# A change to a kernel

A Trainium2 kernel in raw Bass. Each change is traced through the code before it is run; then its result is given, and at the end why.

## The inputs

From the reference program:

~~~python
kernel_name = 'mk_vit_tower_d2_tok_img1024_r4_b76f5e'
~~~

The reference program's inputs, by name, type and shape:

~~~text
x: float32 [64, 3, 96, 96]
L0_tok_W_lin: float32 [256, 768]
L0_tok_b_lin: float32 [256]
L0_tok_class_token: float32 [1, 1, 256]
L0_tok_position_embeddings: float32 [1, 37, 256]
L0_attn_W_up: float32 [256, 256]
L0_attn_b_up: float32 [256]
L0_attn_conv_w: float32 [128, 3]
L0_attn_conv_b: float32 [128]
L0_attn_W_delta: float32 [128, 128]
L0_attn_b_delta: float32 [128]
L0_attn_W_B: float32 [128, 64]
L0_attn_b_B: float32 [64]
L0_attn_W_C: float32 [128, 64]
L0_attn_b_C: float32 [64]
L0_attn_A_log: float32 [128, 64]
L0_attn_D_skip: float32 [128]
L0_attn_W_down: float32 [128, 256]
L0_attn_b_down: float32 [256]
L0_ffn_gate_weight: float32 [8, 256]
L0_ffn_gate_bias: float32 [8]
L0_ffn_up_weights: float32 [8, 128, 256]
L0_ffn_down_weights: float32 [8, 256, 128]
L0_ffn_shared_up_weight: float32 [512, 256]
L0_ffn_shared_down_weight: float32 [256, 512]
L1_attn_W_dq: float32 [256, 64]
L1_attn_W_uq: float32 [64, 256]
L1_attn_W_dkv: float32 [256, 64]
L1_attn_W_uk: float32 [64, 256]
L1_attn_W_uv: float32 [64, 256]
L1_attn_W_o: float32 [256, 256]
L1_ffn_Wr: float32 [256, 8]
L1_ffn_br: float32 [8]
L1_ffn_W1: float32 [8, 256, 512]
L1_ffn_b1: float32 [8, 512]
L1_ffn_W2: float32 [8, 512, 256]
L1_ffn_b2: float32 [8, 256]
~~~

## The kernel

This version passes the check below. Parts that the changes do not touch are left out, as marked.

~~~python
from contextlib import ExitStack
import concourse.bass as bass
from concourse import mybir
P = 128
NI, L = 64, 37
NP = L - 1
T = NI * L
IC = 8
CH = IC * L
NCH = NI // IC
D, HALVES = 256, 2
FK = 6
N = 64
NQ = 4
QI = NI // NQ
QT = QI * L
PAIRS = NI // 2
# ... lines 18 to 20 left out
BLK = 4
NBLK = (L - 1) // BLK
SLOTS = 2 * BLK
# ... lines 24 to 26 left out
THALF = (L + 1) // 2
# ... lines 28 to 36 left out
HEADS, DK = 16, 16
# ... lines 38 to 43 left out
ST = T // P + E8
assert ST % 4 == 2 and ST * P >= (T + E8 * (P - 1)) // P * P
ROW = 2 * D + 2
NR = 5
NOBODY = 1 << 30
F32, BF16, I32 = mybir.dt.float32, mybir.dt.bfloat16, mybir.dt.int32
# ... lines 50 to 52 left out
ds = bass.ds
# ... lines 54 to 58 left out
         ("before", P), ("not_first", E8 * TT), ("tile_ends", TT), ("one8", E8), ("slot_tile", ST),
# ... lines 60 to 75 left out
def bc(ap, axis, n):
    ap = ap.unsqueeze(axis)
    shape = list(ap.shape)
    shape[axis] = n
    return ap.broadcast_to(shape)
def build(nc, small, dense, patches, w_lin, a_rows, up0, dn0, w1, w2, b1, b2, gates_dram, slots,
          rows_dram, delta_dram, h_dram, gate_dram, out):
    with ExitStack() as ctx:
        def sb(name, shape, dt=F32):
            return ctx.enter_context(nc.sbuf_tensor(name, shape, dt))
        def sem(name):
            return ctx.enter_context(nc.semaphore(name))
        RING = SLOTS * STEP
        REST = 16608
        mem = sb("mem", [P, RING + REST])
        AREA = 30720
        def at(off, words, dt=F32):
            v = mem[:, off:off + words]
            return v if dt == F32 else v.bitcast(dt)
        def home(off, words, dt=F32):
            assert off + words <= REST
# ... lines 97 to 103 stand in the diff
        gbc = gflat.rearrange("p (a e t) -> p a e t", a=2, e=E8)
        sq = home(14336, 2 * HALVES * CH).rearrange("p (j k t) -> p j k t", j=2, k=HALVES)
        rstd = home(15520, 2 * CH).rearrange("p (j t) -> p j t", j=2)
        wd = at(29952, NDENSE)
# ... lines 108 to 121 left out
        def carve(words, dt=F32):
            v = area[:, a_off[0]:a_off[0] + words]
# ... lines 124 to 149 stand in the diff
        delta_in = [home(4096 + n * 1024, 1024, BF16).rearrange("p (g t) -> p g t", g=P // 8) for n in range(2)]
        dx_in = [home(6144 + n * 1280, 1024, BF16).rearrange("p (m x n) -> p m x n", m=GROUPS, x=4)
# ... lines 152 to 162 stand in the diff
        sright1 = at(18752, T)
        a_off[0] = 0
        up0s = carve(2 * 1536).rearrange("p (k n) -> p k n", k=2)
        dn0s = carve(12 * D).rearrange("p (j n) -> p j n", j=12)
# ... lines 167 to 212 left out
        ps = ctx.enter_context(nc.psum_tensor("ps", [P, 8, 512], F32))
        def S(name):
            o, w = AT[name]
            return sm[:, o:o + w]
        def W(name):
            o, w = WAT[name]
            return wd[:, o:o + w]
# ... lines 220 to 233 left out
        LN = {n: sem(f"ln_{n}") for n in ("mean", "centered", "squared", "var", "logvar", "rstd", "normed")}
        LN_FROM = {"scan": 0, "moe0": NCH, "attn": 2 * NCH, "moe1": 3 * NCH}
        up_ps, up_left, up_right = sem("up_ps"), sem("up_left"), sem("up_right")
# ... lines 237 to 243 stand in the diff
        h_out, gate_out, kept_back = sem("h_out"), sem("gate_out"), sem("kept_back")
# ... lines 245 to 265 left out
        empty_set, empty_out, bias_in = sem("empty_set"), sem("empty_out"), sem("bias_in")
# ... lines 267 to 334 left out
        def act_rstd(act, s, c, j, bank):
            act.wait_ge(LN["var"], LN_FROM[s] + c + 1)
            act.wait_ge(LN["normed"], LN_FROM[s] + c + 1)
            nc.scalar.activation(rstd[:, j, :], ps[:, bank, 0:CH], ACT.Ln,
                                 bias=S("eps")).then_inc(LN["logvar"], 1)
            act.wait_ge(LN["logvar"], LN_FROM[s] + c + 3)
            nc.scalar.activation(rstd[:, j, :], rstd[:, j, :], ACT.Exp,
                                 scale=-0.5).then_inc(LN["rstd"], 1)
# ... lines 343 to 348 left out
        def dve_scale(dve, s, c, j):
            dve.wait_ge(LN["rstd"], LN_FROM[s] + c + 1)
            dve.wait_ge(LN["centered"], LN_FROM[s] + c + 3)
            nc.vector.tensor_tensor(xn[:, :, ds(c * CH, CH)], xn[:, :, ds(c * CH, CH)],
                                    bc(rstd[:, j, :], 1, HALVES),
                                    ALU.mult).then_inc(LN["normed"], 1)
        def staged(eng, step, lag):
            first = lag + lag % 2
            for k in range(first):
                step(k, k % 2, lambda d: k >= d)
            with eng.Fori(first // 2, NCH // 2) as i:
                for j in range(2):
# ... lines 361 to 366 stand in the diff
            cols = logit_cols(c)
            n = CH + (TP - T if isinstance(c, int) and c == NCH - 1 else 0)
            pe.wait_ge(LN["normed"], LN_FROM[ln] + c + 3)
# ... lines 370 to 448 left out
            def step(c, cj, on):
                if not on(0):
                    return
                n = pieces(c, nt)
                for j in range(n + 2):
                    if on(1) and j == 5:
                        norm_mean(c - 1)
                    if on(1) and j == 8:
                        pe_var(pe, ln, c - 1, 1 - cj, 0)
                    if j < n:
                        g, b = piece(c, j, nt)
                        pe.wait_ge(s["relu"], g + 1)
                        pe_up(up_w, j * P, ds(c * CH, CH), 5 + b).then_inc(s["up"], 1)
                    if j == 0:
                        pe.wait_ge(s["h"], c + 1)
                    if j >= 2:
                        g, b = piece(c, j - 2, nt)
                        pe.wait_ge(s["hid"], g + 4)
                        for m in range(HALVES):
                            mm = nc.tensor.matmul(ps[:, 1 + 2 * cj + m, 0:CH],
                                                  dn_w[:, j - 2, m * P:(m + 1) * P], hid2[:, b, :],
                                                  start=(j == 2 and n == nt), stop=(j == n + 1),
                                                  skip_group_check=True)
                mm.then_inc(s["down"], 1)
# ... lines 473 to 479 left out
            def step(c, cj, on):
                if not on(0):
                    return
                n = pieces(c, nt)
                for j in range(n):
                    g, b = piece(c, j, nt)
                    act.wait_ge(s["up"], g + 1)
                    act.wait_ge(s["hid"], g + 1)
                    nc.scalar.activation(hid[:, b, :], ps[:, 5 + b, 0:CH],
                                         ACT.Relu).then_inc(s["relu"], 1)
                    if on(1) and j == 6:
                        act_square(act, ln, c - 1, 1 - cj)
                if on(1):
                    act_rstd(act, ln, c - 1, 1 - cj, 0)
# ... lines 494 to 497 left out
            def step(c, cj, on):
                if not on(0):
                    dve_center(dve, ln, c - 1, 0)
                    dve_scale(dve, ln, c - 1, 1 - cj)
                    return
                gates_in = s["gates_in0" if cj == 0 else "gates_in1"]
                start = isinstance(c, int) and c == 0
                if start:
                    dve.wait_ge(s["gates_first"], 16)
                else:
                    dve.wait_ge(gates_in, (c - cj) * 8 + 16)
                for j in range(pieces(c, nt)):
                    if start and j == EF:
                        dve.wait_ge(gates_in, 16)
                    g, b = piece(c, j, nt)
                    dve.wait_ge(s["relu"], g + 4)
                    a = hid[:, b, :]
                    if j < E8:
                        nc.vector.tensor_tensor(hid3[:, b, :], a, gbc[:, cj, j, :],
                                                ALU.mult).then_inc(s["gate1"], 1)
                        dve.wait_ge(s["gate1"], c * E8 + j + 1)
                        factor = hid3[:, b, :]
                    else:
                        factor = a
                    nc.vector.tensor_tensor(hid2[:, b, :], a, factor, ALU.mult).then_inc(s["hid"], 1)
                    if on(1) and j == 5:
                        dve_center(dve, ln, c - 1, 0)
                if on(1):
                    dve_scale(dve, ln, c - 1, 1 - cj)
                dve.wait_ge(s["down"], c + 1)
                cs = ds(c * CH, CH)
                nc.vector.tensor_tensor(hF[:, :, cs], hF[:, :, cs], ps[:, 1 + 2 * cj:3 + 2 * cj, 0:CH],
                                        ALU.add).then_inc(s["h"], 1)
# ... lines 531 to 557 left out
        def paired(buf, c0, n):
            i, q = c0 // PAIRS, c0 % PAIRS
            return buf.rearrange("p (q i l) -> p i q l", i=2, l=L)[:, i, q:q + n, :]
        def images(buf, c0, n):
            return buf.rearrange("p (i l) -> p i l", l=L)[:, c0:c0 + n, :]
# ... lines 563 to 581 left out
        def ring_bank(at_):
# ... lines 583 to 588 stand in the diff
        def _(sp):
            for h in range(2):
                ks = slice(h * FK // 2, (h + 1) * FK // 2)
                sp.dma_start(wl[:, ks, :], w_lin[:, ks, :]).then_inc(lin_in[h], 16)
                sp.dma_start(xin[:, 0, ks, :], patches[0, :, ks, :]).then_inc(
# ... lines 594 to 602 left out
            sp.dma_start(a_abs, a_rows).then_inc(a_in, 16)
# ... lines 604 to 611 stand in the diff
            sp.dma_start(gate_dram[:, 0, :], sright).then_inc(gate_out, 16)
            sp.wait_ge(x_ready, NCH)
            sp.dma_start(gate_dram[:, 1, :], xs).then_inc(gate_out, 16)
            def store_rows(which, r, parts, piece_of):
                _, _, t0, t1 = RANGES[r]
# ... lines 617 to 624 left out
            def store_dx(r):
                store_rows(0, r, dx_part, lambda rows, k0, k1: rows[:, 0:k1 - k0, :])
            def store_delta(r):
                l0, l1, _, _ = RANGES[r]
                for i in range(2):
                    for k0, k1 in TOP_TERMS:
                        sp.dma_start(delta_dram[:, k0:k1, i, l0 * PAIRS:l1 * PAIRS],
                                     delta_part[:, 0:k1 - k0, i, l0:l1, :].rearrange("p k l q -> p k (l q)")
                                     ).then_inc(delta_out, 16)
# ... lines 634 to 640 left out
            def load_inject(t):
# ... lines 642 to 647 left out
                for x in range(8):
# ... lines 649 to 673 stand in the diff
                load_inject(t)
# ... lines 675 to 688 left out
            sp.wait_ge(read_ps, 2 * L)
# ... lines 690 to 699 stand in the diff
            sp.dma_start(b1r, b1.partition_broadcast(P)).then_inc(bias_in, 16)
# ... lines 701 to 713 left out
            for u in range(-2, 0):
                load_rows(ST // 4, u)
        @block.gpsimd
# ... lines 717 to 724 stand in the diff
            nc.gpsimd.tensor_copy(a_part[0], a_abs).then_inc(a_step, 1)
            pool.wait_ge(a_step, 1)
            nc.gpsimd.tensor_tensor(a_abs, a_abs, a_part[0], ALU.subtract).then_inc(a_step, 1)
            pool.wait_ge(a_step, 2)
            nc.gpsimd.tensor_copy(a_part[1], a_abs).then_inc(a_step, 1)
            pool.wait_ge(a_step, 3)
            nc.gpsimd.tensor_tensor(a_abs, a_abs, a_part[1], ALU.subtract).then_inc(a_step, 1)
# ... lines 732 to 742 left out
            for e in range(4):
                for i in range(2):
                    nc.gpsimd.tensor_scalar(a_stat[:, :, e, i * N:(i + 1) * N],
                                            a_term.rearrange("p (g n) -> p g n", g=P // 8),
                                            S("own_row")[:, 2 * e + i:2 * e + i + 1], None,
                                            ALU.mult).then_inc(a_ready, 1)
            pool.wait_ge(up_ps, NCH)
# ... lines 750 to 770 stand in the diff
                    pool.wait_ge(read_ps, 2 * (t - SLOTS + 1))
                for i in range(2):
                    for r in range(2):
                        w0 = (y_block(t)[1] * 2 + r) * 8
                        nc.gpsimd.tensor_scalar(
                            c_win4[:, t % SLOTS * 2 + r, :, w0:w0 + 8].rearrange(
                                "p j (x i) -> p j x i", i=2)[:, :, :, i],
                            c_all[:, r * 16:r * 16 + 16, t].rearrange("p (j x) -> p j x", j=4),
                            S("c_half")[:, i:i + 1], None, ALU.mult).then_inc(window, 1)
# ... lines 780 to 785 stand in the diff
                for cj in range(2):
                    c = i * 2 + cj
                    pool.wait_ge(k_copied, c + 1)
                    for p in range(4):
                        pool.wait_ge(scores_ps, c * 4 + p + 1)
                        for a in range(2):
                            for im in range(2):
                                t0 = (2 * p + im) * L
# ... lines 794 to 817 left out
        def _(pe):
            ln = "scan"
            def pe_embed(k, j, on):
                def products(m, start=False):
                    for f in range(FK):
# ... lines 823 to 828 left out
                        mm = nc.tensor.matmul(ps[:, 2 * j + m, 0:IC * NP],
                                              wl[:, f, m * P:(m + 1) * P], xin[:, j, f, :],
                                              start=(f == 0), stop=(f == FK - 1))
                    return mm
                if on(0):
# ... lines 834 to 840 stand in the diff
                    pe.wait_ge(consts_set, 2)
# ... lines 842 to 850 stand in the diff
                    pe.wait_ge(LN["normed"], LN_FROM[ln] + c + 3)
                    pe.wait_ge(up_right, c + 1)
                    for m in range(2):
                        for f in range(HALVES):
                            mm = nc.tensor.matmul(ps[:, 6 + m, 0:CH], w_up[:, f, m * P:(m + 1) * P],
                                                  xn[:, f, ds(c * CH, CH)],
# ... lines 857 to 875 stand in the diff
            pe.wait_ge(up_right, NCH + 1)
            for t in range(2 * THALF):
                th, half = t // 2, t % 2
                mm = nc.tensor.matmul(ps[64 * half:64 * half + 64, 4 + th // 8, th % 8 * N:th % 8 * N + N],
# ... lines 880 to 888 stand in the diff
                                      dx3[:, :, min(t, L - 1)], ident, start=True, stop=True)
# ... lines 890 to 916 left out
            def read_state(t, r):
                yb, tp = y_block(t)
# ... lines 919 to 931 left out
            def turn_y(yb):
                at_ = RING_AT["y", yb]
                pe.wait_ge(y_evicted, yb + 1)
                pe.wait_ge(taken, at_ - DECAY_BANKS + 1)
                for x in range(4):
                    mm = nc.tensor.matmul(ps[:, ring_bank(at_), 0:P], y_rows[yb % 2][:, x * P:(x + 1) * P],
                                          S("turn")[:, x * P:(x + 1) * P], start=(x == 0), stop=(x == 3))
                mm.then_inc(made, 1)
            pe.wait_ge(a_ready, 8)
# ... lines 941 to 947 stand in the diff
                                              delta_in[0][64 * r:64 * r + 64, g, :], start=True, stop=True)
# ... lines 949 to 956 stand in the diff
                        inject(t, m)
# ... lines 958 to 1149 left out
            nc.tensor.matmul(ps[:, 1, 0:TT * E8], S("before"), onehot, start=True, stop=True)
# ... lines 1151 to 1212 left out
        def _(act):
# ... lines 1214 to 1216 left out
            act.sem_inc(LN["logvar"], 2)
# ... lines 1218 to 1221 left out
            def act_embed(k, j, on):
                if on(1):
                    act_square(act, ln, k - 1, 1 - j)
                if on(2):
                    c = k - 2
                    act.wait_ge(up_ps, c + 1)
                    nc.scalar.activation(leftp[:, ds(c * IC, IC), 2:L + 2],
                                         ps[:, 6, 0:CH].rearrange("p (i l) -> p i l", i=IC),
# ... lines 1230 to 1290 stand in the diff
                nc.scalar.activation(decay_slots[b % 2][:, :, 4 * k:4 * k + 4],
                                     ps[:, ring_bank(at_), :].rearrange("p (e t) -> p t e", e=4),
                                     ACT.Exp).then_inc(taken, 1)
            def evict_rows(yb):
                act.wait_ge(read_ps, 4 * yb + 2)
                if yb >= 2:
                    act.wait_ge(made, RING_AT["y", yb - 2] + 1)
                nc.scalar.activation(y_rows[yb % 2], ps[:, Y_BANK, :], ACT.Copy).then_inc(y_evicted, 1)
# ... lines 1299 to 1304 stand in the diff
                                     ACT.Copy).then_inc(taken, 1)
            def copy_grown(t, m):
                for half in range(2):
                    act.wait_ge(grown, 4 * t + m - 1 + half + 1)
                    quad = 2 * m + half
# ... lines 1310 to 1318 stand in the diff
                for m in range(GROUPS):
# ... lines 1320 to 1325 left out
                    for b, k in quads_made(t, m) if t < L else []:
                        if k == 0:
                            act.wait_ge(read_ps, 2 * (BLK * (b - 1) + 1))
                            act.wait_ge(multed, 2 * (BLK * (b - 1) + 1))
                            act.wait_ge(seeded, 4 * (BLK * (b - 1) + 1))
# ... lines 1331 to 1336 stand in the diff
            def act_down(k, j, on):
# ... lines 1338 to 1358 left out
            def act_queries(c, cj):
                act.wait_ge(q_ps, c + 1)
                nc.scalar.activation(qT[cj], ps[:, 6:8, 0:CH], ACT.Copy,
                                     scale=DK ** -0.5).then_inc(q_copied, 1)
# ... lines 1363 to 1451 left out
        def _(dve):
# ... lines 1453 to 1459 left out
            for m in range(HALVES):
# ... lines 1461 to 1463 left out
                nc.vector.tensor_tensor(posb[:, m, 0:1], pos[:, 0:1], S("cls")[:, m:m + 1],
                                        ALU.add).then_inc(pos_ready, 1)
# ... lines 1466 to 1469 left out
            dve.sem_inc(embedded, 4)
            ln = "scan"
            dve.sem_inc(LN["centered"], 2)
# ... lines 1473 to 1478 stand in the diff
                    dve.wait_ge(embedded_ps, k + 1)
                    for m in range(HALVES):
# ... lines 1481 to 1488 stand in the diff
                    dve.wait_ge(up_left, c + 1)
                    nc.vector.tensor_scalar(cv[:, images, :], leftp[:, images, 0:L], w[:, 0:1],
                                            S("conv_b"), ALU.mult, ALU.add).then_inc(conv_step, 1)
                    for s_ in (1, 2):
                        dve.wait_ge(conv_step, c * 3 + s_)
# ... lines 1494 to 1544 stand in the diff
                if m == 0 and (t - 1) % BLK == 0:
# ... lines 1546 to 1549 left out
                nc.vector.tensor_tensor(now[:, gs], now[:, gs], before[:, gs], ALU.mult).then_inc(multed, 1)
# ... lines 1551 to 1573 left out
            for c in range(NCH):
                cs = slice(c * CH, (c + 1) * CH)
# ... lines 1576 to 1583 left out
            def dve_down(k, j, on):
                if on(0):
                    cs = ds(k * CH, CH)
# ... lines 1587 to 1805 left out
    jj, half, r, own_x, i = np.unravel_index(row, (4, 2, 2, 4, 2))
# ... lines 1807 to 1863 left out
    slots = nc.dram_tensor("slots", (ST * P, ROW), F32, kind="Internal").ap()
# ... lines 1865 to 1870 left out
    got = run_bass_kernel_spmd(nc, [arrays], core_ids=[0]).results[0]["out_h"]
    return got.reshape(NI, L, D)
~~~

## The check

Each version is built for the chip and then run in the instruction-level simulator with its race detector on. The run must end, and the outputs must be finite and agree with the reference within bounds. A version can fail by a data race, a semaphore race, a deadlock, NaN or inf, wrong values, a read of memory that it has not written, or a refusal by the build. The simulator fills memory that was never written with NaN and refuses most reads of bytes that still belong to an earlier tile. The race detector takes semaphore waits and drains, with what follows from them, as order. Queue order serves between TensorE's matmuls and transposes, except in the row-tile case below; on another engine it does not order a compute instruction's write after an earlier compute instruction's read, whatever the distance. It also counts as data races, when nothing orders them, two engines on one PSUM bank and 32-partition quadrant, reads included; two matmuls from different row tiles of one tiling mode into one bank and quadrant; and two Pool instructions in which different Q7 cores both read or both write the same 16 partitions, the cores being counted from each operand's start partition. A wait on an engine's compute instruction covers its earlier compute instructions. Most reads of SBUF or PSUM bytes last written under another tensor's name are refused, padding included.

## Change 1, to the kernel above

~~~diff
--- before.py
+++ after.py
@@ -97,7 +97,7 @@
             return at(RING + off, words, dt)
         hT = home(0, HALVES * T).rearrange("p (a i l) -> p a i l", a=HALVES, i=NI)
         hF = hT.rearrange("p a i l -> p a (i l)")
-        hT0 = at(16704, HALVES * T).rearrange("p (a i l) -> p a i l", a=HALVES, i=NI)
+        hT0 = at(16416, HALVES * T).rearrange("p (a i l) -> p a i l", a=HALVES, i=NI)
         hF0 = hT0.rearrange("p a i l -> p a (i l)")
         xn = home(4736, HALVES * TP).rearrange("p (a t) -> p a t", a=HALVES)
         gflat = home(9600, 2 * E8 * CH)
@@ -124,26 +124,28 @@
             a_off[0] += words
             assert a_off[0] <= AREA, a_off[0]
             return v if dt == F32 else v.bitcast(dt)
-        xin = at(21440, 2 * FK * IC * NP).rearrange("p (j k n) -> p j k n", j=2, k=FK)
-        wl = at(24896, FK * D).rearrange("p (k d) -> p k d", k=FK)
-        empty = at(27552, ROW)
+        xin = at(24704, 2 * FK * IC * NP).rearrange("p (j k n) -> p j k n", j=2, k=FK)
+        wl = at(28160, FK * D).rearrange("p (k d) -> p k d", k=FK)
+        empty = at(29504, ROW)
         leftp = at(0, NI * (L + 2)).rearrange("p (i l) -> p i l", i=NI)
         cv = at(2496, T).rearrange("p (i l) -> p i l", i=NI)
         cvF = cv.rearrange("p i l -> p (i l)")
         sright = at(4864, T)
         xs = at(7232, T)
-        dz = at(9600, T)
-        dx = dz
+        dx = at(9600, T)
         delta = at(11968, T)
-        a_abs = at(9600, P // 8 * N)
-        a_part = [at(10624 + k * P // 16 * N, P // 16 * N, BF16) for k in range(3)]
-        a_term = at(12160, P // 16 * N, BF16)
-        b_rest = at(0, THALF * P).rearrange("p (t n) -> p t n", t=THALF)
-        dx_rest = at(2432, THALF * P).rearrange("p (t n) -> p t n", t=THALF)
-        delta_rest = at(14336, T).rearrange("p (i l q) -> p i l q", i=2, l=L)
-        dx_part = at(16704, 3 * THALF * P // 2, BF16).rearrange("p (k t n) -> p k t n", k=3, t=THALF)
-        b_part = at(20352, 3 * THALF * P // 2, BF16).rearrange("p (k t n) -> p k t n", k=3, t=THALF)
-        delta_part = at(24000, 3 * T // 2, BF16).rearrange("p (k i l q) -> p k i l q", k=3, i=2, l=L)
+        a_abs = home(11168, P // 8 * N)
+        a_part = [home(12192 + k * P // 16 * N, P // 16 * N, BF16) for k in range(3)]
+        a_term = home(13728, P // 16 * N, BF16)
+        sig = at(14336, 4 * CH).rearrange("p (w j t) -> p w j t", w=2, j=2)
+        z_now = at(15520, 2 * CH).rearrange("p (j t) -> p j t", j=2)
+        cut_now = at(16112, CH).rearrange("p (l q) -> p l q", l=L)
+        dx_rest = [home(15584 + n * 512, 512).rearrange("p (t n) -> p t n", t=4) for n in range(2)]
+        dx_part = at(16416, 3 * THALF * P // 2, BF16).rearrange("p (k t n) -> p k t n", k=3, t=THALF)
+        b_part = at(24704, 3 * THALF * P // 2, BF16).rearrange("p (k t n) -> p k t n", k=3, t=THALF)
+        b_rest = [at(0, 4 * P).rearrange("p (t n) -> p t n", t=4),
+                  home(11168, (THALF - 4) * P).rearrange("p (t n) -> p t n", t=THALF - 4)]
+        delta_part = at(21152, 3 * T // 2, BF16).rearrange("p (k i l q) -> p k i l q", k=3, i=2, l=L)
         slot = [at(n * STEP, STEP) for n in range(SLOTS)]
         decay_slots = [at(n * BLK * STEP, BLK * STEP).rearrange("p (t d) -> p t d", d=P) for n in range(2)]
         a_stat = home(0, 4096, BF16).rearrange("p (g e n) -> p g e n", g=P // 8, e=4)
@@ -152,11 +154,11 @@
                  for n in range(INJ)]
         b_in = [home(6144 + n * 1280 + 1024, 256, BF16).rearrange("p (m n) -> p m n", m=GROUPS)
                 for n in range(INJ)]
-        yF = home(9984, T)
+        yF = home(11168, T)
         y3 = yF.rearrange("p (i l) -> p i l", i=NI)
-        c_win = home(12352, SLOTS * 256)
+        c_win = home(13536, SLOTS * 256)
         c_win4 = c_win.rearrange("p (s j w) -> p s j w", s=2 * SLOTS, j=4)
-        c_all = home(14400, PAIRS * L).rearrange("p (q l) -> p q l", q=PAIRS)
+        c_all = home(9984, PAIRS * L).rearrange("p (q l) -> p q l", q=PAIRS)
         y_rows = [home(15584 + n * 512, 512) for n in range(2)]
         gated = yF
         xs1 = at(16384, T)
@@ -237,7 +239,7 @@
         conv_step, x_ready = sem("conv_step"), sem("x_ready")
         zc_ps, z_copied, c_copied = sem("zc_ps"), sem("z_copied"), sem("c_copied")
         soft_step, delta_ready, dx_ready = sem("soft_step"), sem("delta_ready"), sem("dx_ready")
-        right_ready, soft_abs = sem("right_ready"), sem("soft_abs")
+        right_ready, soft_abs, sig_step = sem("right_ready"), sem("soft_abs"), sem("sig_step")
         a_in, a_exp, a_step, a_ready = sem("a_in"), sem("a_exp"), sem("a_step"), sem("a_ready")
         b_ps, b_biased, b_split = sem("b_ps"), sem("b_biased"), sem("b_split")
         dx_ps, piece_copied, piece_cut = sem("dx_ps"), sem("piece_copied"), sem("piece_cut")
@@ -361,6 +363,10 @@
                     step(i * 2 + j, j, lambda d: True)
             for k in range(NCH, NCH + lag):
                 step(k, k % 2, lambda d: k - d < NCH)
+        LAG = 7
+        def chunks_in_step(step):
+            for k in range(NCH + LAG):
+                step(k, k % 2, lambda d: 0 <= k - d < NCH)
         def logit_cols(c):
             return ds(c * CH, CH + (TP - T if isinstance(c, int) and c == NCH - 1 else 0))
         def pe_logits(pe, s, ln, c, bank, w):
@@ -583,6 +589,9 @@
             return at_ % DECAY_BANKS
         def block_taken(b):
             return RING_AT[b, QUADS - 1] + 1
+        CUTS, DX_CUTS = 2 * NCH, 10
+        def pair_rows(c):
+            return c * IC // PAIRS, slice(c * IC % PAIRS, c * IC % PAIRS + IC)
         RANGES = ((0, 9, 0, 4), (9, L, 4, THALF))
         DX_BANKS = (0, 1, 2, 3, 7)
         @block.sync
@@ -604,8 +613,6 @@
             with sp.Fori(1, NCH // 2) as i:
                 for j in range(2):
                     load_patches(i * 2 + j, j)
-            sp.wait_ge(empty_set, 2)
-            sp.dma_start(slots.rearrange("(t p) w -> p t w", p=P), bc(empty, 1, ST)).then_inc(empty_out, 16)
             sp.wait_ge(embedded, 4 + 2 * NCH)
             sp.dma_start(h_dram, hF0).then_inc(h_out, 16)
             sp.wait_ge(right_ready, NCH)
@@ -649,25 +656,24 @@
                     rows = slice(16 * x, 16 * x + 16)
                     sp.dma_start(dx_in[n][rows, :, x % 4, :], dx_rows[rows]).then_inc(inject_in[n], 16)
                 sp.dma_start(b_in[n], b_rows).then_inc(inject_in[n], 16)
+            sp.wait_ge(piece_cut, CUTS)
+            store_delta(0)
             sp.wait_ge(b_split, 4)
             store_b(0)
-            sp.wait_ge(piece_cut, 3)
-            store_delta(0)
             sp.wait_ge(zeros_set, 4)
             sp.wait_ge(delta_out, 16 * 6)
             load_delta(0)
-            sp.wait_ge(piece_cut, 8)
+            sp.wait_ge(piece_cut, CUTS + 2)
             store_dx(0)
             load_delta(1)
             sp.wait_ge(factors_out, 16 * 12)
             for t in range(INJ):
                 load_inject(t)
-            sp.wait_ge(piece_cut, 6)
             store_delta(1)
+            sp.wait_ge(piece_cut, CUTS + DX_CUTS)
+            store_dx(1)
             sp.wait_ge(b_split, 8)
             store_b(1)
-            sp.wait_ge(piece_cut, 16)
-            store_dx(1)
             for t in range(INJ, L):
                 if t == 8:
                     sp.wait_ge(factors_out, 16 * 24)
@@ -690,10 +696,11 @@
             sp.wait_ge(added, 2 * L)
             sp.dma_start(up0s, up0).then_inc(ffn0_in, 16)
             sp.dma_start(dn0s, dn0).then_inc(ffn0_in, 16)
-            sp.wait_ge(empty_out, 16)
             sp.wait_ge(scan_h, NCH + 2)
             sp.dma_start(w1s, w1).then_inc(ffn1_in, 16)
             sp.dma_start(w2s, w2).then_inc(ffn1_in, 16)
+            sp.wait_ge(empty_set, 2)
+            sp.dma_start(slots.rearrange("(t p) w -> p t w", p=P), bc(empty, 1, ST)).then_inc(empty_out, 16)
             sp_gates(sp, MOE["moe0"])
             sp.wait_ge(attn_h, NCH)
             sp.wait_ge(MOE["moe1"]["logits_turned"], 1)
@@ -717,8 +724,6 @@
         def _(pool):
             nc.gpsimd.memset(ones[:], 1.0 / D).then_inc(consts_set, 1)
             nc.gpsimd.memset(leftp, 0.0).then_inc(consts_set, 1)
-            nc.gpsimd.memset(empty[:, 0:ROW - 1], 0.0).then_inc(empty_set, 1)
-            nc.gpsimd.memset(empty[:, ROW - 1:ROW].bitcast(I32), NOBODY).then_inc(empty_set, 1)
             nc.gpsimd.iota(token[:], pattern=[[P, TT]], base=0, channel_multiplier=1).then_inc(token_set, 1)
             pool.wait_ge(small_in, 16)
             pool.wait_ge(a_exp, 1)
@@ -750,21 +755,24 @@
             for n in range(INJ):
                 nc.gpsimd.memset(dx_in[n], 0.0).then_inc(zeros_set, 1)
             pool.wait_ge(LN["normed"], LN_FROM["scan"] + NCH + 2)
+            pool.wait_ge(a_ready, 8)
             nc.gpsimd.memset(c_win, 0.0).then_inc(zeros_set, 1)
             pool.wait_ge(h_out, 16)
             for r, (_, _, t0, t1) in enumerate(RANGES):
                 ts = slice(t0, t1)
-                pool.wait_ge(b_biased, 2 if r == 0 else 6)
-                nc.gpsimd.tensor_copy(b_part[:, 0, ts, :], b_rest[:, ts, :]).then_inc(b_split, 1)
+                rest = b_rest[r]
+                pool.wait_ge(b_biased, 2 if r == 0 else 8)
+                if r == 1:
+                    pool.wait_ge(piece_cut, CUTS + DX_CUTS)
+                nc.gpsimd.tensor_copy(b_part[:, 0, ts, :], rest).then_inc(b_split, 1)
                 pool.wait_ge(b_split, 4 * r + 1)
-                nc.gpsimd.tensor_tensor(b_rest[:, ts, :], b_rest[:, ts, :], b_part[:, 0, ts, :],
+                nc.gpsimd.tensor_tensor(rest, rest, b_part[:, 0, ts, :], ALU.subtract).then_inc(b_split, 1)
+                pool.wait_ge(b_split, 4 * r + 2)
+                nc.gpsimd.tensor_copy(b_part[:, 1, ts, :], rest).then_inc(b_split, 1)
+                pool.wait_ge(b_split, 4 * r + 3)
+                nc.gpsimd.tensor_tensor(b_part[:, 2, ts, :], rest, b_part[:, 1, ts, :],
                                         ALU.subtract).then_inc(b_split, 1)
-                pool.wait_ge(b_split, 4 * r + 2)
-                nc.gpsimd.tensor_copy(b_part[:, 1, ts, :], b_rest[:, ts, :]).then_inc(b_split, 1)
-                pool.wait_ge(b_split, 4 * r + 3)
-                nc.gpsimd.tensor_tensor(b_part[:, 2, ts, :], b_rest[:, ts, :], b_part[:, 1, ts, :],
-                                        ALU.subtract).then_inc(b_split, 1)
-            pool.wait_ge(c_copied, NCH + 2)
+            pool.wait_ge(c_copied, NCH)
             pool.wait_ge(zeros_set, 4)
             for t in range(L):
                 if t >= SLOTS:
@@ -780,6 +788,8 @@
             pool.wait_ge(injected, 2 * L)
             pool.wait_ge(grown, 4 * L)
             nc.gpsimd.memset(xn[:, :, T:TP], 0.0).then_inc(zeros_set, 1)
+            nc.gpsimd.memset(empty[:, 0:ROW - 1], 0.0).then_inc(empty_set, 1)
+            nc.gpsimd.memset(empty[:, ROW - 1:ROW].bitcast(I32), NOBODY).then_inc(empty_set, 1)
             mask = S("head_of_row")
             pool.wait_ge(MOE["moe0"]["h"], NCH + 2)
             with pool.Fori(0, NCH // 2) as i:
@@ -834,7 +844,7 @@
                     start = isinstance(k, int) and k == 0
                     if not start:
                         pe.wait_ge(patches_in[j], (k - j) * 8 + 16)
-                    if not isinstance(k, int):
+                    if k >= 2:
                         pe.wait_ge(embedded, k * 2 + 2)
                     products(0, start)
                 if isinstance(k, int) and k == 1:
@@ -842,9 +852,25 @@
                     pe.wait_ge(pos_ready, 6)
                 if on(1):
                     pe.wait_ge(embedded, k * 2 + 4)
+                    if on(5):
+                        pe.wait_ge(z_copied, k - 4)
                     pe_mean(pe, ln, k - 1, 4)
                 if on(0):
                     products(1).then_inc(embedded_ps, 1)
+                if on(4):
+                    c = k - 4
+                    i = pair_rows(c)[0]
+                    pe.wait_ge(x_ready, c + 1)
+                    pe.wait_ge(LN["logvar"], LN_FROM[ln] + min(k - 2, NCH - 1) + 3)
+                    if c >= 1:
+                        pe.wait_ge(c_copied, c)
+                    nc.tensor.matmul(ps[64 * i:64 * i + 64, 5, 0:CH], w_c, paired(xs, c * IC, IC),
+                                     start=True, stop=True)
+                    pe.wait_ge(LN["centered"], LN_FROM[ln] + min(k - 1, NCH - 1) + 3)
+                    if c >= 1:
+                        pe.wait_ge(z_copied, c)
+                    nc.tensor.matmul(ps[:, 4, 0:CH], W("w_delta"), paired(xs, c * IC, IC),
+                                     start=True, stop=True).then_inc(zc_ps, 1)
                 if on(2):
                     c = k - 2
                     pe.wait_ge(dense_in, 16)
@@ -857,19 +883,14 @@
                                                   start=(f == 0), stop=(f == 1))
                     mm.then_inc(up_ps, 1)
                 if on(1):
+                    if on(4):
+                        pe.wait_ge(c_copied, k - 3)
                     pe_var(pe, ln, k - 1, 1 - j, 5)
-            staged(pe, pe_embed, 2)
+            w_b, w_c = W("w_bc")[:, 0:N], W("w_bc")[:, N:2 * N]
+            chunks_in_step(pe_embed)
             pe.wait_ge(embedded, 4 + 2 * NCH)
-            w_b, w_c = W("w_bc")[:, 0:N], W("w_bc")[:, N:2 * N]
-            for c in range(NCH):
-                i = c * 2 // NCH
-                pe.wait_ge(x_ready, c + 1)
-                pe.wait_ge(z_copied, c + 1)
-                nc.tensor.matmul(ps[:, c % 2, 0:CH], W("w_delta"), paired(xs, c * IC, IC),
-                                 start=True, stop=True)
-                pe.wait_ge(c_copied, c + 1)
-                nc.tensor.matmul(ps[64 * i:64 * i + 64, 2 + c % 2, 0:CH], w_c, paired(xs, c * IC, IC),
-                                 start=True, stop=True).then_inc(zc_ps, 1)
+            pe.wait_ge(c_copied, NCH)
+            pe.wait_ge(z_copied, NCH)
             xs3 = xs.rearrange("p (i l) -> p i l", i=NI)
             dx3 = dx.rearrange("p (i l) -> p i l", i=NI)
             pe.wait_ge(LN["normed"], LN_FROM["scan"] + NCH + 2)
@@ -880,9 +901,7 @@
                                       xs3[:, :, min(t, L - 1)], w_b, start=True, stop=True)
                 if t % 16 == 15 or t == L:
                     mm.then_inc(b_ps, 1)
-            pe.wait_ge(dx_ready, NQ)
-            pe.wait_ge(z_copied, NCH + 2)
-            pe.wait_ge(c_copied, NCH + 2)
+            pe.wait_ge(dx_ready, NCH)
             for t in range(2 * THALF):
                 th, half = t // 2, t % 2
                 mm = nc.tensor.matmul(ps[64 * half:64 * half + 64, DX_BANKS[th // 4], th % 4 * P:th % 4 * P + P],
@@ -941,7 +960,7 @@
             pe.wait_ge(delta_loaded[0], 16)
             for k in range(QUADS):
                 if k < DECAY_BANKS:
-                    pe.wait_ge(piece_cut, 6 + 2 * k + 1)
+                    pe.wait_ge(piece_cut, CUTS + 2 * k + 1)
                     g, r = k // 2, k % 2
                     for e in range(4):
                         mm = nc.tensor.matmul(ps[:, k, e * BT:(e + 1) * BT], a_stat[64 * r:64 * r + 64, g, e, :],
@@ -949,8 +968,8 @@
                     mm.then_inc(made, 1)
                 else:
                     make_quad(0, k)
-            pe.wait_ge(piece_cut, 15)
-            pe.wait_ge(b_biased, 6)
+            pe.wait_ge(piece_cut, CUTS + DX_CUTS - 1)
+            pe.wait_ge(b_biased, 8)
             for t in range(L + 1):
                 for m in range(GROUPS):
                     if t < L and m % 2 == 0:
@@ -1230,61 +1249,66 @@
                                          ACT.Identity, bias=S("b_up")[:, 0:1]).then_inc(up_left, 1)
                     nc.scalar.activation(sright[:, ds(c * CH, CH)], ps[:, 7, 0:CH], ACT.Identity,
                                          bias=S("b_up")[:, 1:2]).then_inc(up_right, 1)
+                if on(5):
+                    c = k - 5
+                    cs = ds(c * CH, CH)
+                    act.wait_ge(soft_abs, c + 1)
+                    nc.scalar.activation(delta[:, cs], delta[:, cs], ACT.Exp).then_inc(soft_step, 1)
+                    act.wait_ge(soft_step, 2 * c + 1)
+                    nc.scalar.activation(delta[:, cs], delta[:, cs], ACT.Ln, bias=1.0).then_inc(soft_step, 1)
+                if on(7):
+                    c = k - 7
+                    i, qs = pair_rows(c)
+                    act.wait_ge(piece_cut, 2 * c + 1)
+                    nc.scalar.activation(delta_part[:, 1, i, :, qs], cut_now, ACT.Copy).then_inc(piece_copied, 1)
+                if on(6):
+                    c = k - 6
+                    i, qs = pair_rows(c)
+                    act.wait_ge(delta_ready, c + 1)
+                    nc.scalar.activation(delta_part[:, 0, i, :, qs],
+                                         delta[:, c * CH:(c + 1) * CH].rearrange("p (q l) -> p l q", q=IC),
+                                         ACT.Copy).then_inc(piece_copied, 1)
+                if on(4):
+                    c = k - 4
+                    i, qs = pair_rows(c)
+                    half = slice(64 * i, 64 * i + 64)
+                    act.wait_ge(zc_ps, c + 1)
+                    nc.scalar.activation(c_all[half, qs, :], ps[half, 5, 0:CH].rearrange("p (q l) -> p q l", q=IC),
+                                         ACT.Identity, bias=S("b_cc")[half]).then_inc(c_copied, 1)
+                    if c >= 2:
+                        act.wait_ge(delta_ready, c - 1)
+                    nc.scalar.activation(z_now[:, c % 2, :], ps[:, 4, 0:CH], ACT.Identity,
+                                         bias=S("b_delta")).then_inc(z_copied, 1)
                 if on(1):
                     act_rstd(act, ln, k - 1, 1 - j, 5)
-            staged(act, act_embed, 2)
-            nc.scalar.preload_act_table(ACT.Silu)
-            def act_silu(k, j, on):
-                if on(0):
-                    act.wait_ge(conv_step, k * 3 + 3)
-                    nc.scalar.activation(paired(xs, k * IC, IC), images(cvF, k * IC, IC),
-                                         ACT.Silu).then_inc(x_ready, 1)
-                if on(1):
-                    c = k - 1
-                    act.wait_ge(zc_ps, c + 1)
-                    nc.scalar.activation(dz[:, ds(c * CH, CH)], ps[:, 1 - j, 0:CH], ACT.Identity,
-                                         bias=S("b_delta")).then_inc(z_copied, 1)
-                    half = slice(64 * (c * 2 // NCH), 64 * (c * 2 // NCH) + 64)
-                    pairs_of = slice(c * IC % PAIRS, c * IC % PAIRS + IC)
-                    nc.scalar.activation(c_all[half, pairs_of, :],
-                                         ps[half, 3 - j, 0:CH].rearrange("p (q l) -> p q l", q=IC),
-                                         ACT.Identity, bias=S("b_cc")[half]).then_inc(c_copied, 1)
-                if on(0):
-                    nc.scalar.activation(sright[:, ds(k * CH, CH)], sright[:, ds(k * CH, CH)],
-                                         ACT.Silu).then_inc(right_ready, 1)
-            act.wait_ge(up_right, NCH + 1)
-            act.sem_inc(z_copied, 2)
-            act.sem_inc(c_copied, 2)
-            act.wait_ge(LN["normed"], LN_FROM["scan"] + NCH + 2)
-            act.wait_ge(a_ready, 8)
-            for k in range(NCH + 1):
-                act_silu(k, k % 2, lambda d: 0 <= k - d < NCH)
-            nc.scalar.preload_act_table_set("natural_log_exp_and_others")
-            act.wait_ge(z_copied, NCH + 2)
-            for q in range(NQ):
-                qs = slice(q * QT, (q + 1) * QT)
-                act.wait_ge(soft_abs, q + 1)
-                nc.scalar.activation(delta[:, qs], delta[:, qs], ACT.Exp).then_inc(soft_step, 1)
-                act.wait_ge(soft_step, 2 * q + 1)
-                nc.scalar.activation(delta[:, qs], delta[:, qs], ACT.Ln, bias=1.0).then_inc(soft_step, 1)
-            delta4 = delta.rearrange("p (i q l) -> p i l q", i=2, q=PAIRS)
-            act.wait_ge(delta_ready, NQ)
+                if on(3):
+                    c = k - 3
+                    cs = slice(c * CH, (c + 1) * CH)
+                    act.wait_ge(conv_step, c * 3 + 3)
+                    act.wait_ge(up_right, c + 2)
+                    if c >= 2:
+                        act.wait_ge(x_ready, c - 1)
+                        act.wait_ge(right_ready, c - 1)
+                    for w_, arg in enumerate((cvF[:, cs], sright[:, cs])):
+                        nc.scalar.activation(sig[:, w_, c % 2, :], arg, ACT.Exp, scale=-1.0).then_inc(sig_step, 1)
+                    for w_ in range(2):
+                        act.wait_ge(sig_step, 6 * c + 1 + w_)
+                        nc.scalar.activation(sig[:, w_, c % 2, :], sig[:, w_, c % 2, :], ACT.Ln,
+                                             bias=1.0).then_inc(sig_step, 1)
+                    for w_ in range(2):
+                        act.wait_ge(sig_step, 6 * c + 3 + w_)
+                        nc.scalar.activation(sig[:, w_, c % 2, :], sig[:, w_, c % 2, :], ACT.Exp,
+                                             scale=-1.0).then_inc(sig_step, 1)
+            chunks_in_step(act_embed)
             act.wait_ge(h_out, 16)
-            for r, (l0, l1, _, _) in enumerate(RANGES):
-                for i in range(2):
-                    nc.scalar.activation(delta_part[:, 0, i, l0:l1, :], delta4[:, i, l0:l1, :],
-                                         ACT.Copy).then_inc(piece_copied, 1)
-                act.wait_ge(piece_cut, 3 * r + 2)
-                nc.scalar.activation(delta_part[:, 1, :, l0:l1, :], delta_rest[:, :, l0:l1, :],
-                                     ACT.Copy).then_inc(piece_copied, 1)
             for k in range(5):
                 ts = slice(4 * k, min(4 * k + 4, THALF))
                 n = (ts.stop - ts.start) * P
                 act.wait_ge(dx_ps, k + 1)
                 nc.scalar.activation(dx_part[:, 0, ts, :].rearrange("p t n -> p (t n)"), ps[:, DX_BANKS[k], 0:n],
                                      ACT.Copy).then_inc(piece_copied, 1)
-                act.wait_ge(piece_cut, 6 + 2 * k + 1)
-                nc.scalar.activation(dx_part[:, 1, ts, :], dx_rest[:, ts, :], ACT.Copy).then_inc(piece_copied, 1)
+                act.wait_ge(piece_cut, CUTS + 2 * k + 1)
+                nc.scalar.activation(dx_part[:, 1, ts, :], dx_rest[k % 2][:, 0:ts.stop - ts.start, :], ACT.Copy).then_inc(piece_copied, 1)
             def exp_quad(b, k):
                 at_ = RING_AT[b, k]
                 act.wait_ge(made, at_ + 1)
@@ -1299,6 +1323,8 @@
             def copy_y(yb):
                 at_ = RING_AT["y", yb]
                 act.wait_ge(made, at_ + 1)
+                if yb == 0:
+                    act.wait_ge(b_split, 8)
                 got = ps[:, ring_bank(at_), 0:P].rearrange("p (i l) -> p i l", i=NI)
                 n = 1 if yb == 0 else 2
                 nc.scalar.activation(y3[:, :, max(2 * yb - 1, 0):2 * yb + 1], got[:, :, 2 - n:2],
@@ -1310,9 +1336,9 @@
                     nc.scalar.activation(slot[slot_of(t)][:, quad * 512:(quad + 1) * 512], ps[:, GROW_BANK + half, :],
                                          ACT.Copy).then_inc(copied, 1)
             act.wait_ge(gate_out, 32)
-            act.wait_ge(dx_ready, NQ)
-            act.wait_ge(piece_cut, 16)
-            act.wait_ge(b_split, 8)
+            act.wait_ge(dx_ready, NCH)
+            act.wait_ge(piece_cut, CUTS + DX_CUTS)
+            act.wait_ge(b_split, 4)
             for k in range(QUADS):
                 exp_quad(0, k)
             for t in range(L + 1):
@@ -1331,6 +1357,7 @@
                             if b == 1:
                                 act.wait_ge(delta_out, 16 * 12)
                                 act.wait_ge(factors_out, 16 * 24)
+                                act.wait_ge(b_split, 8)
                         exp_quad(b, k)
             copy_y(NYB - 1)
             ln = "moe0"
@@ -1473,6 +1500,14 @@
             dve.sem_inc(LN["normed"], 2)
             w = S("conv_w")
             def dve_embed(k, j, on):
+                if on(4):
+                    c = k - 4
+                    dve.wait_ge(sig_step, 6 * c + 6)
+                    nc.vector.tensor_tensor(paired(xs, c * IC, IC), cv[:, c * IC:(c + 1) * IC, :],
+                                            sig[:, 0, c % 2, :].rearrange("p (i l) -> p i l", i=IC),
+                                            ALU.mult).then_inc(x_ready, 1)
+                    nc.vector.tensor_tensor(sright[:, c * CH:(c + 1) * CH], sright[:, c * CH:(c + 1) * CH],
+                                            sig[:, 1, c % 2, :], ALU.mult).then_inc(right_ready, 1)
                 if on(1):
                     dve_center(dve, ln, k - 1, 4)
                 if on(0):
@@ -1481,8 +1516,19 @@
                         nc.vector.tensor_tensor(hT0[:, m, ds(k * IC, IC), 1:L],
                                                 ps[:, 2 * j + m, 0:IC * NP].rearrange("p (i l) -> p i l", i=IC),
                                                 bc(posb[:, m, 1:L], 1, IC), ALU.add).then_inc(embedded, 1)
+                if on(5):
+                    c = k - 5
+                    cs = slice(c * CH, (c + 1) * CH)
+                    dve.wait_ge(soft_step, 2 * c + 2)
+                    nc.vector.scalar_tensor_tensor(out=delta[:, cs], in0=z_now[:, c % 2, :], scalar=0.0,
+                                                   in1=delta[:, cs], op0=ALU.max,
+                                                   op1=ALU.add).then_inc(delta_ready, 1)
                 if on(1):
                     dve_scale(dve, ln, k - 1, 1 - j)
+                if on(5):
+                    dve.wait_ge(delta_ready, c + 1)
+                    nc.vector.tensor_tensor(paired(dx, c * IC, IC), delta[:, cs].rearrange("p (q l) -> p q l", q=IC),
+                                            paired(xs, c * IC, IC), ALU.mult).then_inc(dx_ready, 1)
                 if on(2):
                     c = k - 2
                     images = ds(c * IC, IC)
@@ -1494,51 +1540,49 @@
                         nc.vector.scalar_tensor_tensor(out=cv[:, images, :], in0=leftp[:, images, s_:L + s_],
                                                        scalar=w[:, s_:s_ + 1], in1=cv[:, images, :],
                                                        op0=ALU.mult, op1=ALU.add).then_inc(conv_step, 1)
-            staged(dve, dve_embed, 2)
-            for q in range(NQ):
-                qs = slice(q * QT, (q + 1) * QT)
-                dve.wait_ge(z_copied, (q + 1) * NCH // NQ + 2)
-                nc.vector.scalar_tensor_tensor(out=delta[:, qs], in0=dz[:, qs], scalar=-1.0,
-                                               in1=dz[:, qs], op0=ALU.mult,
-                                               op1=ALU.min).then_inc(soft_abs, 1)
+                if on(7):
+                    c = k - 7
+                    i, qs = pair_rows(c)
+                    dve.wait_ge(piece_copied, 2 * c + 2)
+                    nc.vector.tensor_tensor(delta_part[:, 2, i, :, qs], cut_now, delta_part[:, 1, i, :, qs],
+                                            ALU.subtract).then_inc(piece_cut, 1)
+                if on(6):
+                    c = k - 6
+                    i, qs = pair_rows(c)
+                    dve.wait_ge(piece_copied, 2 * c + 1)
+                    if c >= 1:
+                        dve.wait_ge(piece_cut, 2 * c)
+                    nc.vector.tensor_tensor(cut_now, delta[:, c * CH:(c + 1) * CH].rearrange("p (q l) -> p l q", q=IC),
+                                            delta_part[:, 0, i, :, qs], ALU.subtract).then_inc(piece_cut, 1)
+                if on(4):
+                    c = k - 4
+                    cs = slice(c * CH, (c + 1) * CH)
+                    dve.wait_ge(z_copied, c + 1)
+                    nc.vector.scalar_tensor_tensor(out=delta[:, cs], in0=z_now[:, c % 2, :], scalar=-1.0,
+                                                   in1=z_now[:, c % 2, :], op0=ALU.mult,
+                                                   op1=ALU.min).then_inc(soft_abs, 1)
+            chunks_in_step(dve_embed)
             dve.wait_ge(x_ready, NCH)
-            for k in range(3):
-                n = min(8, THALF - 8 * k)
+            for k, t0, t1 in ((0, 0, 4), (0, 4, 8), (1, 8, 16), (2, 16, THALF)):
+                n = t1 - t0
                 dve.wait_ge(b_ps, k + 1)
+                rest = b_rest[0] if t0 == 0 else b_rest[1][:, t0 - 4:t1 - 4, :]
                 for i in range(2):
-                    got = ps[:, 4 + k, 0:n * N].rearrange("p (t n) -> p t n", t=n)
-                    rest = b_rest[:, 8 * k:8 * k + n, i * N:(i + 1) * N]
-                    nc.vector.scalar_tensor_tensor(out=rest, in0=got, scalar=S("own_half")[:, i:i + 1],
+                    got = ps[:, 4 + k, (t0 - 8 * k) * N:(t1 - 8 * k) * N].rearrange("p (t n) -> p t n", t=n)
+                    nc.vector.scalar_tensor_tensor(out=rest[:, :, i * N:(i + 1) * N], in0=got,
+                                                   scalar=S("own_half")[:, i:i + 1],
                                                    in1=bc(S("b_b")[:, i * N:(i + 1) * N], 1, n),
                                                    op0=ALU.mult, op1=ALU.add).then_inc(b_biased, 1)
-            for q in range(NQ):
-                qs = slice(q * QT, (q + 1) * QT)
-                dve.wait_ge(soft_step, 2 * q + 2)
-                nc.vector.scalar_tensor_tensor(out=delta[:, qs], in0=dz[:, qs], scalar=0.0,
-                                               in1=delta[:, qs], op0=ALU.max,
-                                               op1=ALU.add).then_inc(delta_ready, 1)
-            dve.wait_ge(delta_ready, NQ)
-            for q in range(NQ):
-                nc.vector.tensor_tensor(paired(dx, q * QI, QI), images(delta, q * QI, QI), paired(xs, q * QI, QI),
-                                        ALU.mult).then_inc(dx_ready, 1)
-            delta4 = delta.rearrange("p (i q l) -> p i l q", i=2, q=PAIRS)
-            for r, (l0, l1, _, _) in enumerate(RANGES):
-                for i in range(2):
-                    dve.wait_ge(piece_copied, 3 * r + i + 1)
-                    nc.vector.tensor_tensor(delta_rest[:, i, l0:l1, :], delta4[:, i, l0:l1, :],
-                                            delta_part[:, 0, i, l0:l1, :], ALU.subtract).then_inc(piece_cut, 1)
-                dve.wait_ge(piece_copied, 3 * r + 3)
-                nc.vector.tensor_tensor(delta_part[:, 2, :, l0:l1, :], delta_rest[:, :, l0:l1, :],
-                                        delta_part[:, 1, :, l0:l1, :], ALU.subtract).then_inc(piece_cut, 1)
             for k in range(5):
                 ts = slice(4 * k, min(4 * k + 4, THALF))
                 n = ts.stop - ts.start
-                dve.wait_ge(piece_copied, 6 + 2 * k + 1)
-                nc.vector.tensor_tensor(dx_rest[:, ts, :],
+                rest = dx_rest[k % 2][:, 0:n, :]
+                dve.wait_ge(piece_copied, CUTS + 2 * k + 1)
+                nc.vector.tensor_tensor(rest,
                                         ps[:, DX_BANKS[k], 0:n * P].rearrange("p (t n) -> p t n", t=n),
                                         dx_part[:, 0, ts, :], ALU.subtract).then_inc(piece_cut, 1)
-                dve.wait_ge(piece_copied, 6 + 2 * k + 2)
-                nc.vector.tensor_tensor(dx_part[:, 2, ts, :], dx_rest[:, ts, :], dx_part[:, 1, ts, :],
+                dve.wait_ge(piece_copied, CUTS + 2 * k + 2)
+                nc.vector.tensor_tensor(dx_part[:, 2, ts, :], rest, dx_part[:, 1, ts, :],
                                         ALU.subtract).then_inc(piece_cut, 1)
             GW = GP * P
             def decay_state(t, m):
~~~

### Trace

1. Hunks in order:
- hT0 moves to 16416.
- xin, wl and empty move. dz goes; dx stays at 9600. a_abs, a_part and a_term move to home 11168 to 14240. sig, z_now and cut_now are new. dx_rest and the part buffers move, delta_rest goes, and b_rest splits in two.
- yF, c_win and c_all move.
- sig_step is added. chunks_in_step (LAG 7), CUTS and pair_rows are added.
- SP: the empty store moves late; the piece_cut thresholds change.
- Pool: the empty memsets move late, `a_ready` is waited for before c_win, and the b split changes.
- PE: the delta/c matmuls join the embed steps on banks 4 and 5.
- ACT: SiLU becomes Exp/Ln/Exp per chunk. The old silu block goes, with its `act.wait_ge(a_ready, 8)`.
- DVE: chunked softplus and cuts, then a four-part b loop.

2. Map of the ring area, in words: leftp 0–2496, cv to 4864, sright to 7232, xs to 9600, dx to 11968, delta to 14336. Then sig (4·296) reaches 15520, z_now 16112, cut_now 16408. hT0 runs 16416–21152, delta_part to 24704, xin (3456) to 28160, wl (1536) to 29696, and wd starts at 29952. During embed these are disjoint. empty, 29504–30018, covers the ends of wl and wd, but its memset now follows `pool.wait_ge(grown, 4 * L)`, which PE posts after its embed work. Its overlap with later carves is in lines left out.

3. Map of the home area: c_all 9984–11168, yF 11168–13536, c_win 13536–15584, y_rows to 16608. a_abs is 11168–12192, a_part 12192–13728, a_term 13728–14240. b_rest[1] is 15·128 = 1920 words, 11168–13088. It therefore lies on all of a_abs and on a_part[0] and part of a_part[1]. dx_rest, 15584–16608, lies on rstd. These overlaps are tested below.

4. Does the pipeline deadlock? Step 3: ACT makes sig for c=0, with sig_step reaching 6. Step 4: DVE waits `sig_step, 6`, posts x_ready 1. PE waits x_ready 1, logvar 5 (initial 2, chunk 2 gives the fifth, in ACT step 3) and centered 6 (chunk 3, DVE step 4), then posts zc_ps 1. ACT copies both, and DVE posts soft_abs 1. Step 5: soft_step 2, delta_ready 1, dx_ready 1. Step 6: piece_copied 1, piece_cut 1. Step 7: ACT on(7) gives piece_copied 2, and on(6) for c=1 gives 3; DVE waits for 2, then 3 with piece_cut 2. These match. The last step, k=14, has c=7: piece_copied 16, piece_cut 16 = CUTS. No cycle.

5. Are banks 4 and 5 ordered? PE's mean at on(5) waits `z_copied, k - 4`, so chunk k−5 has left bank 4. The delta matmul waits for centered of chunk min(k−1,7). On bank 5, the c matmul waits for the logvar read of chunk k−2, and pe_var waits `c_copied, k - 3`, chunk k−4. Both turns close.

6. Are the two-deep buffers, and the single cut_now, reused safely? sig waits for x_ready and right_ready c−1, which count chunk c−2. z_now waits for delta_ready c−1. cut_now waits for piece_cut 2c and piece_copied 2c+1, which follows ACT's on(7) read of the previous chunk. That is order by completion, not by the queue alone.

7. dx_rest on rstd: DVE reads rstd for the last normed, and DVE later writes dx_rest. The write waits on piece_copied 17, from ACT after dx_ps, from PE after its wait for `LN["normed"]` at NCH+2. Closed. c_win (Pool) over sq, rstd and a_term waits for normed and a_ready 8. Closed by those lines.

8. What orders b_rest[1] after the A work? Pool copies a_abs to a_part[0], subtracts in place in a_abs, copies to a_part[1], subtracts again, and only then makes a_term and a_stat, ending at a_ready 8. DVE's writer in the second part (t 4–8) targets 11168–11680, which is a_abs. The third targets 11680–12704, which is a_abs and a_part[0]. DVE waits `x_ready, NCH`, an own-engine count, and `b_ps, k + 1`.

9. Does b_ps carry Pool's progress? Before those matmuls PE waits embedded, c_copied, z_copied, normed, up_right and x_ready. The only Pool count among PE's printed waits there is `consts_set, 2`, for the ones and leftp memsets, which Pool issues before `a_exp`. PE's `pe.wait_ge(a_ready, 8)` stands after the b and dx products. c_copied and z_copied come from ACT, whose step waits are on PE and DVE counts. ACT gave Pool a_exp, but it no longer waits for a_ready: the removed silu block held that wait. Through it, the earlier z_copied, on which PE waited before each x product, carried Pool's completion.

10. Does any other route exist? h_out comes from SP after embedded, and is not waited on before these DVE writes; SP's embed path waits on DVE and ACT counts. The printed DVE steps wait on sig_step, embedded_ps, soft_step, delta_ready, up_left, conv_step, piece_copied, piece_cut, z_copied and the LN counts, none from Pool. Some DVE setup lines are left out, but they precede the embed and nothing printed suggests a wait for the A split there. The new Pool-side a_ready wait protects c_win only. So Pool's a_abs and a_part reads and writes are unordered with DVE's b_rest[1] writes, however far apart in time; the detector counts order, not distance.

11. The rest, briefly. b_rest[0] on leftp: DVE's last leftp reads post conv_step, which comes back through ACT's conv_step wait and DVE's sig_step wait. b_part over xin follows b_biased, so PE is past the embed. copy_y waits `b_split, 8` before yF covers b_rest[1]. exp_quad(0) waits `b_split, 4` before ring word 0. SP's counts reach 16, 18 and 26 as used. SiLU as x·exp(−ln(1+exp(−x))) is sound for moderate x.

12. Forecast: the counts and banks hold up. The riskiest new access is DVE's write of b_rest[1] over a_abs and a_part, and no printed line orders it after Pool's A split. A data race is the expected first failure, with some doubt left by the omitted set-up lines.

Verdict before the run: it fails with a data race (chance of passing: 27 in 100).

### Result

The version failed with a data race.

~~~text
RaceCondition: Single-core race (core 0)
WRITE(mem) without proper synchronization with prior op READ(mem) which is Pool instruction #13, but this WRITE is only synchronized with Pool instructions through #6.
Prior Instruction I-694 :  PL TensorCopy wait:S[a_step]>=4 out=[dt.bfloat16@mem_set+91968:[[98752, 128], [1, 1024]]] in=[dt.float32@mem_set+43936:[[49376, 128], [1, 1024]]]  update:S[a_step]++1
Current Instruction I-9965 : DVE TensorScalarPtr wait:S[b_ps]>=1 out=[dt.float32@mem_set+43936:[[49376, 128], [128, 4], [1, 64]]] in=[dt.float32@ps_set+2304:[[4096, 128], [1, 256]], dt.float32@sm_set+477:[[1345, 128], [1, 1]], dt.float32@sm_set+86:[[1345, 128], [0, 4], [1, 64]]] op0=AluOpType.mult reverse0=False op1=AluOpType.add reverse1=False apply_transpose=False is_tensor_scalar_addr=False is_scalar_tensor_tensor=True is_tensor_tensor_scan=False negate_second_output=False  update:S[b_biased]++1
~~~

## Trying a fix

Steps 8 to 10 found this. The message's READ is Pool's copy of `a_abs` to `a_part[1]`, after `a_step` 4; the WRITE is DVE's first on `b_rest[1]`, at 43936 = 32768 + 11168. `b_ps` 1 carries Pool only through #6, so DVE itself must await `a_ready` 8.

~~~diff
--- before.py
+++ after.py
@@ -1564,4 +1564,5 @@
             chunks_in_step(dve_embed)
             dve.wait_ge(x_ready, NCH)
+            dve.wait_ge(a_ready, 8)
             for k, t0, t1 in ((0, 0, 4), (0, 4, 8), (1, 8, 16), (2, 16, THALF)):
                 n = t1 - t0
~~~

The eighth `a_ready` follows every access of Pool to `a_abs` and `a_part`, so one wait covers all parts of `b_rest[1]`. Pool's A split waits for nothing that DVE does after its embed steps, as far as printed, and PE already uses the count 8, so a deadlock is unlikely. The larger risk is a hidden fault, above all in the late `empty` buffer, whose overlap with later carves is not printed. Chance of passing: 75 in 100.

The patched version passed the check.

The pass confirms that the `a_ready` wait closes the race; the patched version was not run on a chip. The READ goes to `a_part[2]`, not `a_part[1]`: its output at bf16 offset 91968 is word 45984 = 32768 + 13216, and `a_part[1]` is written after `a_step` 2. That the eighth `a_ready` follows every access of Pool to `a_abs` and `a_part` rests partly on left-out lines. It is a cure and keeps the layout. Placed before the loop, it also holds back the `b_rest[0]` part, which needs no such order, and gives up that overlap with Pool's split. "DVE itself must await" is too strong: PE waiting for `a_ready` 8 before the products that post `b_ps` would also order the writes.

## Why change 1 failed

The rule is that two engines' accesses to the same words, at least one of them a write, need a chain of waits between them, and that a wait on an engine's compute instruction covers its earlier compute instructions. Before the change ACT waited for `a_ready` 8 ahead of posting `x_ready`, so `b_ps` followed the A split, and `b_rest` lay elsewhere.

On a chip (not run) the Trainium skill's architecture page calls unsynced access to the same memory a real hazard. A late Pool would read bias-added B rows as A. The long embed may hide it, but nothing guarantees that.

The trace in hindsight. The forecast was right. Step 9 decided it, with step 8's addresses.

Step 2 is false in "covers the ends of wl and wd": `wd` begins at 29952, so `empty` (29504 to 30018) covers the last 192 words of `wl` and the first 66 of `wd`.

Step 8 goes from the second subtract straight to `a_term`; the message shows the copy of `a_abs` to `a_part[2]` after that subtract, and it is this copy that the write races with.

Step 9 is too broad in "carried Pool's completion" for "each x product": the old `act.sem_inc(z_copied, 2)` preceded the `a_ready` wait and met PE's first two `z_copied` waits; `x_ready` carried the order there. "ACT gave Pool a_exp" rested on left-out lines.

Step 10's doubt about DVE's omitted set-up lines is settled by the message's #6 against #13. Its "DVE and ACT counts" for SP is off: the printed waits there, `embedded`, `right_ready` and `x_ready`, are all posted by DVE after the change. The patched version showed no second fault.

To carry over. When a change puts a new buffer on another engine's scratch and also deletes a block, list the waits in the deleted block and follow each new writer's semaphores back to the scratch's last reader.
